# A change to a kernel

A Trainium2 kernel in raw Bass. Each change is traced through the code before it is run; then its result is given, and at the end why.

## The inputs

From the reference program:

~~~python
kernel_name = 'mk_xattn_ffn_d2_seqx_r4_0a30f8'
~~~

The reference program's inputs, by name, type and shape:

~~~text
x: float32 [16, 112, 256]
ctx_1024: float32 [16, 375, 256]
mask_BxS_bk1: bool [16, 112]
L0_xattn_Wq: float32 [256, 1024]
L0_xattn_Wk: float32 [256, 1024]
L0_xattn_Wv: float32 [256, 1024]
L0_xattn_Wo: float32 [1024, 256]
L0_xattn_bo: float32 [256]
L0_ffn_gate_w: float32 [2, 256]
L0_ffn_w1: float32 [2, 256, 1024]
L0_ffn_b1: float32 [2, 1024]
L0_ffn_w2: float32 [2, 1024, 256]
L0_ffn_b2: float32 [2, 256]
L0_ffn_sw1: float32 [256, 1024]
L0_ffn_sb1: float32 [1024]
L0_ffn_sw2: float32 [1024, 256]
L0_ffn_sb2: float32 [256]
L1_ffn_weight_int8: int8 [256, 256]
L1_ffn_weight_scale: float32 [256, 1]
L1_ffn_bias: float32 [256]
~~~

## The kernel

This version passes the check below. Parts that the changes do not touch are left out, as marked.

~~~python
from contextlib import ExitStack
import concourse.bass as bass
from concourse import mybir
F32 = mybir.dt.float32
F32R = mybir.dt.float32r
BF16 = mybir.dt.bfloat16
I8 = mybir.dt.int8
U8 = mybir.dt.uint8
I32 = mybir.dt.int32
ALU = mybir.AluOpType
ACT = mybir.ActivationFunctionType
AX = mybir.AxisListType
P = 128
LN_EPS = 1e-5
# ... lines 15 to 19 left out
NORM_OPS = 13
# ... lines 21 to 25 left out
def build_program(nc, x, ctx_t, ctx_n, row_mask, wq, wk, wv, wo, bo, gate, ffn_up, ffn_b1, ffn_down, ffn_b2,
                  w_int8, w_scale, q_bias, out):
    S, B, D = x.shape
# ... lines 29 to 43 left out
    GB = 4
# ... lines 45 to 61 left out
    def is_slot(s):
        return 0 <= s < NS and SEGMENTS[s][0] == "slot"
    with ExitStack() as ctx:
        def sb(name, shape, dt=F32, stack=ctx):
            return stack.enter_context(nc.sbuf_tensor(name, shape, dt))
        def sem(name):
            return ctx.enter_context(nc.semaphore(name))
        bank = [ctx.enter_context(nc.psum_tensor(f"bank{i}", [P, 512], F32)) for i in range(8)]
        bank_b = [bank[6 + i][:, :].bitcast(BF16) for i in range(2)]
        heads_bank = [bank[6], bank[7]]
        x_all = sb("x_all", [S, B, D])
        ident = sb("ident", [P, P])
        ident_b = sb("ident_b", [P, P], BF16)
        bo_row = sb("bo_row", [S, D])
        xn_t = sb("xn_t", [P, KT, B, S])
        class Norm:
            def __init__(self, name, n):
                self.stats = sb(f"{name}_stats", [S, n, 6])
                self.moments = sb(f"{name}_moments", [S, n, 2])
                self.var = sb(f"{name}_var", [S, n])
                self.half = sb(f"{name}_half", [S, n])
                self.bits = sb(f"{name}_bits", [S, n], I32)
                self.rstd = self.bits[:, :].bitcast(F32)
                self.term = sb(f"{name}_term", [S, n])
                self.step = sem(f"{name}_step")
        norm1, norm2, norm3, norm4 = Norm("norm1", B), Norm("norm2", 2), Norm("norm3", GB), Norm("norm4", B)
        b1_col = sb("b1_col", [P, 3, MT])
        b2_part = sb("b2_part", [P, 3, KT])
        b2_col = sb("b2_col", [P, KT])
        gate_in = sb("gate_in", [P, KT, 2])
        gate_diff = sb("gate_diff", [P, KT])
        gate_row = sb("gate_row", [S, D])
        gate_work = sb("gate_work", [P, D])
        gate_rep = gate_work[:, 0:KT * S].rearrange("p (k s) -> p k s", k=KT)
        gate_sum = sb("gate_sum", [S, 2])
        upto = sb("upto", [S, S], BF16)
        ones_b = sb("ones_b", [S, P], BF16)
        ones = sb("ones", [P, 2])
        chosen = sb("chosen", [S, 2], BF16)
        chosen_sum = sb("chosen_sum", [S, 2], BF16)
        token = sb("token", [S, B])
        from_end = sb("from_end", [S, B])
        rank = sb("rank", [S, 2])
        offset = sb("offset", [S, 2])
        place = sb("place", [S, B], I32)
        place_now = sb("place_now", [S, 1], I32)
        mask_words = sb("mask_words", [S, B // 4], I32)
        mask_u8 = mask_words[:, :].bitcast(U8)
        mask_bias = sb("mask_bias", [S, B])
        neg_max = sb("neg_max", [S, HH])
        row_sum = sb("row_sum", [S, HH])
# ... lines 113 to 118 stand in the diff
        out_scale = sb("out_scale", [P, KT])
        abs_row = sb("abs_row", [P, 1])
        abs_all = sb("abs_all", [P, 1])
        x_scale_rcp = sb("x_scale_rcp", [P, 1])
        x_scale = sb("x_scale", [P, 1])
        with ExitStack() as shared:
            wo_hi, wo_lo = (sb(f"wo_{n}", [P, H // 2, D], F32R, shared) for n in ("hi", "lo"))
        stage = [sb(f"stage{i}", [P, 2048]) for i in range(2)]
        up_hi, up_lo, down_hi, down_lo = {}, {}, {}, {}
        def ffn_weights(e, stack):
            up_hi[e] = sb(f"up_hi{e}", [P, KT, HID], F32R, stack)
            up_lo[e] = sb(f"up_lo{e}", [P, KT, HID], F32R, stack)
            down_hi[e] = sb(f"down_hi{e}", [P, MT, D], F32R, stack)
            down_lo[e] = sb(f"down_lo{e}", [P, MT, D], F32R, stack)
        ffn_weights(SHARED_W, ctx)
        with ExitStack() as attn:
            wq_hi, wq_lo = up_hi[SHARED_W], up_lo[SHARED_W]
            wk_hi, wk_lo = (t[SHARED_W][:, :, :].rearrange("p m d -> p (m d)").rearrange("p (k n) -> p k n", k=KT)
                            for t in (down_hi, down_lo))
            wq_sb = sb("wq_sb", [P, KT, INNER], F32, attn)
            xq_hi, xq_lo = (sb(f"xq_{n}", [P, KT, 2 * S], F32R, attn) for n in ("hi", "lo"))
            wv_hi, wv_lo = (sb(f"wv_{n}", [P, KT, INNER], F32R, attn) for n in ("hi", "lo"))
            ctx_raw = sb("ctx_raw", [P, KT, CP], F32, attn)
            ctx_hi, ctx_lo = ([sb(f"ctx_{n}{i}", [P, KT, CP], F32R, attn) for i in range(2)] for n in ("hi", "lo"))
            k_parts, q_parts = [None, None], [None, None]
            k_parts[0] = sb("k_parts0", [P, 2, PAIRS, CP], F32R, attn)
            q_parts[0] = sb("q_parts0", [P, 2, PAIRS, 2 * S], F32R, attn)
            wo_sb = sb("wo_sb", [P, H // 2, D], F32, attn)
            k_parts[1] = sb("k_parts1", [P, 2, PAIRS, CP], F32R, attn)
            q_parts[1] = sb("q_parts1", [P, 2, PAIRS, 2 * S], F32R, attn)
            v_sb = [sb(f"v{c}", [CJ, JT, 512], F32, attn) for c in range(2)]
            probs = [sb(f"probs{i}", [S, C], F32, attn) for i in range(HH)]
            probs_t = [sb(f"probs_t{i}", [CJ, JT, S], F32, attn) for i in range(QUAD)]
            with ExitStack() as shared:
                heads_t = sb("heads_t", [P, PAIRS, S], F32, shared)
            heads_hi = sb("heads_hi", [P, PAIRS, S], F32R, attn)
        with ExitStack() as ffn:
            xs_hi, xs_lo = ([sb(f"xs_{n}{e}", [P, KT, GT], F32R, ffn) for e in range(2)] for n in ("hi", "lo"))
            ffn_weights(FIRST_W, ffn)
            ffn_weights(SECOND_W, ffn)
            hid = [sb(f"hid{i}", [P, GT], F32, ffn) for i in range(2)]
            hid_hi, hid_lo = ([sb(f"hid_{n}{i}", [P, GT], F32R, ffn) for i in range(3)] for n in ("hi", "lo"))
            y_t = sb("y_t", [P, KT, GT], F32, ffn)
            xn_more = sb("xn_more", [S, 2 * D], F32, ffn)
            xn += [xn_more[:, i * D:(i + 1) * D] for i in range(2)]
            rows_in = [sb(f"rows_in{i}", [S, GB, D], F32, ffn) for i in range(2)]
            y_rows = [sb(f"y_rows{i}", [S, 2 * D], F32, ffn) for i in range(2)]
            idle_hid = sb("idle_hid", [P, 2, MT], F32, ffn)
            idle_pair = sb("idle_pair", [P, 2, MT, 2], F32R, ffn)
            idle_row = sb("idle_row", [2, 2 * D], F32, ffn)
            b2_both = sb("b2_both", [P, KT], F32, ffn)
# ... lines 170 to 172 left out
            which = sb("which", [P, CHOSEN], I32, ffn)
# ... lines 174 to 214 left out
        weights_hi = sem("weights_hi")
        weights_split = sem("weights_split")
        ctx_loaded = sem("ctx_loaded")
        ctx_rounded = sem("ctx_rounded")
        ctx_split = sem("ctx_split")
        consts = sem("consts")
        pool_step = sem("pool_step")
        xn_ready = [sem(f"xn_ready{i}") for i in range(3)]
        xn_turned = [sem(f"xn_turned{i}") for i in range(3)]
        xn_t_ready = [sem(f"xn_t_ready{i}") for i in range(3)]
        bo_added = sem("bo_added")
        proj_ready = [sem(f"proj_ready{i}") for i in range(2)]
        proj_used = [sem(f"proj_used{i}") for i in range(2)]
        hi_ready = sem("hi_ready")
        scores_ready = sem("scores_ready")
        max_ready = sem("max_ready")
        exp_ready = sem("exp_ready")
        rcp_ready = sem("rcp_ready")
        probs_ready = sem("probs_ready")
        turned_ready = sem("turned_ready")
        probs_t_ready = [sem(f"probs_t_ready{i}") for i in range(2)]
        heads_ready = sem("heads_ready")
        heads_t_ready = sem("heads_t_ready")
        heads_split = sem("heads_split")
        wo_rounded = sem("wo_rounded")
        wo_split = sem("wo_split")
        wo_ready = sem("wo_ready")
        x_added = sem("x_added")
        gate_step = sem("gate_step")
        gate_turned = sem("gate_turned")
        gate_row_ready = sem("gate_row_ready")
        lists_ready = sem("lists_ready")
        blank_ready = sem("blank_ready")
        blanked = sem("blanked")
        gate_summed = sem("gate_summed")
        chosen_ready = sem("chosen_ready")
        counted = sem("counted")
        rank_ready = sem("rank_ready")
        place_ready = sem("place_ready")
        sum_ready = sem("sum_ready")
        scattered = sem("scattered")
        total_ready = sem("total_ready")
        which_step = sem("which_step")
        which_ready = sem("which_ready")
        idle_step = sem("idle_step")
        idle_ready = sem("idle_ready")
        b2_ready = sem("b2_ready")
        rows_loaded = [sem(f"rows_loaded{i}") for i in range(2)]
        rows_turned = sem("rows_turned")
        rows_hi = sem("rows_hi")
        y_rows_ready = sem("y_rows_ready")
        stored = [sem(f"stored{i}") for i in range(2)]
# ... lines 267 to 272 stand in the diff
        up_ready = sem("up_ready")
        relu_ready = sem("relu_ready")
        hid_rounded = sem("hid_rounded")
        hid_ready = sem("hid_ready")
        down_ready = sem("down_ready")
        y_ready = sem("y_ready")
        y_turned = sem("y_turned")
        y_added = sem("y_added")
        ring_n_loaded = [sem(f"ring_n_loaded{i}") for i in range(9)]
        ring_t_loaded = [sem(f"ring_t_loaded{i}") for i in range(9)]
        energy_ready = sem("energy_ready")
        masked_ready = sem("masked_ready")
        neg_ready = sem("neg_ready")
        p2_ready = sem("p2_ready")
        p2_turned = sem("p2_turned")
        p2_t_ready = sem("p2_t_ready")
        rcp2_ready = sem("rcp2_ready")
        mix_ready = sem("mix_ready")
        x2_added = sem("x2_added")
        scale_step = sem("scale_step")
        all_max = sem("all_max")
        out_scale_ready = sem("out_scale_ready")
        extreme_step = sem("extreme_step")
        mask_ready = sem("mask_ready")
        ratio_ready = sem("ratio_ready")
        clip_ready = sem("clip_ready")
        own_ratio_ready = sem("own_ratio_ready")
        clipped = sem("clipped")
        xi_turned = sem("xi_turned")
        xi_t_ready = sem("xi_t_ready")
        acc_ready = sem("acc_ready")
        abs_zeroed = sem("abs_zeroed")
        ident_b_ready = sem("ident_b_ready")
        out_t_ready = sem("out_t_ready")
        out_turned = sem("out_turned")
        result_ready = sem("result_ready")
        out_stored = sem("out_stored")
        block = ctx.enter_context(nc.Block())
        PAIR_UNIT, Q_UNIT, K_UNIT, V_UNIT = -1, 0, 1, 5
        COUNT_COL = D
        Y_OUT = 1
        def turn_y_stage(s):
            if s + 1 == FIRST_SLOT or s == NS - 1:
                return 4
            return 3 if s == NS - 2 else 6
        def turn_rows_stage(s):
            return 6 if s + 1 == FIRST_SLOT else 3
        def down_banks(s):
            return (bank[3], bank[4]) if s % 2 == 0 else (bank[5], bank[6])
        MISC_BANK, IDLE_BANK = bank[7], bank[6]
        def energy_bank(t):
            return bank[t % 2]
# ... lines 325 to 339 left out
        class Units:
# ... lines 341 to 359 left out
            def first(self, which):
                return next(k for step in self.steps() for k in step if k % 2 == which)
# ... lines 362 to 384 left out
        for c in range(2):
            for src, hi, lo in ((wk, wk_hi, wk_lo), (wv, wv_hi, wv_lo)):
                half = slice(512 * c, 512 * c + 512)
# ... lines 388 to 432 left out
        def _(eng):
# ... lines 434 to 438 left out
            def load_wq(c):
                half = slice(512 * c, 512 * c + 512)
# ... lines 441 to 507 left out
                r = t % NR
                if t >= NR:
                    eng.wait_ge(energy_ready, t - NR + 1)
                eng.dma_start(ring_t[r][:, :, 0:C], ctx_t[t]).then_inc(ring_t_loaded[r], 16)
                if t >= NR:
                    eng.wait_ge(mix_ready, t - NR + 1)
                eng.dma_start(ring_n[r], ctx_n[t].rearrange("(j p) d -> p j d", j=JT)).then_inc(ring_n_loaded[r], 16)
            eng.wait_ge(scattered, 16 * B)
            load_rows(0)
            load_piece(EXPERT_PIECE + 3)
            load_rows(1)
            eng.wait_ge(which_ready, 1)
            experts = [eng.value_load(which[0:1, i:i + 1], min_val=1, max_val=2) for i in range(CHOSEN)]
            load_chosen(0, experts[0])
            load_rows(2)
            load_rows(3)
            store_rows(0)
            load_chosen(1, experts[1])
            load_rows(4)
            store_rows(1)
            load_chosen(2, experts[2])
            store_rows(2)
            eng.wait_ge(weights_split, len(PIECES))
            load_ring(0)
            load_ring(1)
            eng.wait_ge(down_ready, FIRST_SLOT + SLOTS - 1)
            store_rows(3)
            load_ring(2)
            eng.wait_ge(down_ready, FIRST_SLOT + SLOTS)
            store_rows(4)
            for t in range(3, 2 + len(ring_late)):
                load_ring(t)
            eng.wait_ge(y_merged, 2)
            for t in range(2 + len(ring_late), B):
                load_ring(t)
            for i in range(NG):
                for j in range(2):
                    eng.wait_ge(result_ready, 2 * i + j + 1)
                    b = GB * i + 2 * j
                    eng.dma_start(out[:, b:b + 2, :], result[i][:, 2 * D * j:2 * D * j + 2 * D]
                                  .rearrange("s (g d) -> s g d", g=2)).then_inc(out_stored, 16)
            eng.wait_ge(out_stored, 16 * 2 * NG)
        @block.gpsimd
        def _(eng):
            eng.memset(ctx_raw[:, :, C:CP], 0.0).then_inc(consts, 1)
            eng.memset(ident[:, :], 0.0).then_inc(pool_step, 1)
            eng.wait_ge(pool_step, 1)
            eng.affine_select(out=ident[:, :], in_=ident[:, :], compare_op=ALU.not_equal, fill=1.0, base=0,
                              pattern=[[-1, P]], channel_multiplier=1).then_inc(consts, 1)
            eng.memset(ident_b[:, :], 0.0).then_inc(pool_step, 1)
            eng.wait_ge(pool_step, 2)
            eng.affine_select(out=ident_b[:, :], in_=ident_b[:, :], compare_op=ALU.not_equal, fill=1.0, base=0,
# ... lines 560 to 565 stand in the diff
            eng.memset(chosen_sum[:, :], 0.0).then_inc(lists_ready, 1)
            eng.iota(place[:, :], pattern=[[S, B]], base=0, channel_multiplier=1).then_inc(pool_step, 1)
            eng.wait_ge(pool_step, 5)
            eng.affine_select(out=upto[:, :], in_=upto[:, :], compare_op=ALU.is_ge, fill=0.0, base=0,
                              pattern=[[1, S]], channel_multiplier=-1).then_inc(lists_ready, 1)
            eng.tensor_copy(token[:, :], place[:, :]).then_inc(pool_step, 1)
            eng.wait_ge(pool_step, 6)
            eng.tensor_scalar(from_end[:, :], token[:, :], -1.0, float(ROWS), ALU.mult, ALU.add).then_inc(lists_ready, 1)
            def add_bo(b):
                eng.wait_ge(xn_ready[0], b + 1)
                eng.tensor_tensor(x_all[:, b, :], x_all[:, b, :], bo_row[:, :], ALU.add).then_inc(bo_added, 1)
            def batch(b, last=False):
                for c, u in ((0, 2 * b), (1, 2 * b + 1)):
                    for s in range(HH):
                        g = HH * u + s
                        if s == 4 and c == 1 and not last:
                            add_bo(b + 1)
                        scattering = s == 4 and c == 1 and not (isinstance(b, int) and b < 2)
                        if scattering:
                            eng.wait_ge(place_ready, b - 1)
                        eng.wait_ge(rcp_ready, g + 1)
                        eng.tensor_tensor(probs[s][:, :], probs[s][:, :], row_rcp[:, s:s + 1].broadcast_to([S, C]),
                                          ALU.mult).then_inc(probs_ready, 1)
                        if scattering:
                            scatter(b - 2, xn[1])
            def scatter(b, rows):
                to = place[:, b:b + 1] if isinstance(b, int) else place_now[:, :]
                eng.indirect_dma_start(routed, bass.IndirectOffsetOnAxis(to, 0), rows, None).then_inc(scattered, 16)
            eng.wait_ge(bo_loaded, 16)
            add_bo(0)
            batch(0)
            eng.wait_ge(blanked, 16)
            batch(1)
            with eng.Fori(2, B - 1) as b:
                batch(b)
            batch(B - 1, last=True)
            eng.wait_ge(place_ready, B - 1)
            scatter(B - 2, xn[1])
            scatter(B - 1, xn[0])
            def gather(g):
                if g >= 2:
                    eng.wait_ge(y_merged, g - 1)
                for j in range(GB):
                    b = GB * g + j
                    eng.indirect_dma_start(y_back[g % 2][:, j, :], None, answers,
                                           bass.IndirectOffsetOnAxis(place[:, b:b + 1], 0)) \
                       .then_inc(gathered[g % 2], 16)
            for h in range(2):
                eng.wait_ge(stored[h], 16 * SLOTS)
            for g in range(NG):
                gather(g)
# ... lines 617 to 623 left out
        def _(eng):
# ... lines 625 to 664 left out
            def exponential(visit, v, i):
                r = QUAD * v + i
                eng.wait_ge(max_ready, QUAD * visit + i + 1)
                eng.activation(probs[r][:, :], SCORE_BANKS[i][0:S, 0:C], ACT.Exp,
                               bias=neg_max[:, r:r + 1], accum_out=row_sum[:, r:r + 1]).then_inc(exp_ready, 1)
# ... lines 670 to 743 left out
            def normalise_group(g):
# ... lines 745 to 747 left out
                for j in range(GB):
                    eng.activation(xn[j], x_all[:, GB * g + j, :], ACT.Identity, scale=norm3.rstd[:, j:j + 1],
                                   bias=shift3[:, j:j + 1]).then_inc(xn_ready[2], 1)
# ... lines 751 to 760 left out
            def y_out(s):
# ... lines 762 to 766 left out
                for k in range(KT):
                    eng.activation(y_t[:, k, :], down_banks(s)[k][:, 0:GT], ACT.Identity, bias=output_bias(s, k)) \
# ... lines 769 to 781 left out
            def relu(s, m):
# ... lines 783 to 786 left out
                if is_slot(s) and s - FIRST_SLOT == 2 and m == 0:
                    eng.wait_ge(which_ready, 2)
                bias = hidden_bias(s, m)
                o = eng.activation(hid[n % 2][:, :], bank[n % 3][:, 0:GT], ACT.Relu, bias=bias)
                if not is_slot(s):
                    o = eng.activation(hid_hi[n % 3][:, :], bank[n % 3][:, 0:GT], ACT.Relu, bias=bias)
                o.then_inc(relu_ready, 1)
            eng.wait_ge(mask_ready, 1)
            for s in range(NS):
                for m in range(MT):
                    relu(s, m)
                    if (s, m) in SPLIT_AT:
                        i, h = SPLIT_AT[s, m]
                        if i >= CHOSEN_PIECE:
                            eng.wait_ge(down_ready, s)
                        piece_hi(i, h)
                    if s == 0 and m == 6:
                        for j in range(2):
                            tokens_out(1, B - 2 + j, bank[6][:, KT * S * j:KT * S * (j + 1)])
                    if s >= 1 and m == Y_OUT:
                        y_out(s - 1)
                    if m == turn_y_stage(s) + 1 and is_slot(s - 1):
                        y_rows_out(s - 1)
                    if m == turn_rows_stage(s) + 1 and is_slot(s + 1):
                        rows_out(s + 1)
                    if s == NS - 1 and m == 5:
                        normalise_group(0)
            group_out(0)
            y_out(NS - 1)
            def masked(t):
                eng.wait_ge(energy_ready, t + 1)
                if t >= 2:
                    eng.wait_ge(p2_turned, t - 1)
                eng.activation(energy[t % 2], energy_bank(t)[0:S, 0:C], ACT.Identity,
                               scale=XSCALE, bias=mask_bias[:, t:t + 1]).then_inc(masked_ready, 1)
            def soft(t):
                j = t % HH
                eng.wait_ge(neg_ready, t + 1)
                eng.activation(attn_p[t % 2], energy[t % 2], ACT.Exp, bias=neg_max[:, j:j + 1],
                               accum_out=row_sum[:, j:j + 1]).then_inc(p2_ready, 1)
            def attn_out(t):
                eng.wait_ge(p2_turned, t + 1)
                eng.activation(attn_t[t % 2][:, :, :], turned_bank(t)[0:CJ, 0:JT * S]
                               .rearrange("p (j s) -> p j s", j=JT), ACT.Copy).then_inc(p2_t_ready, 1)
            for t in range(B):
                masked(t)
                if t >= 1:
                    attn_out(t - 1)
                soft(t)
                if t % GB == 1 and t // GB + 1 < NG:
                    normalise_group(t // GB + 1)
# ... lines 838 to 843 stand in the diff
                for j in range(VECTOR_RATIOS[i], GB):
                    b = GB * i + j
                    o = eng.activation(ratio[i % 2][:, j * D:(j + 1) * D], x_all[:, b, :], ACT.Identity,
                                       scale=ratio_scale[:, b:b + 1], bias=ratio_shift[:, b:b + 1])
                o.then_inc(ratio_ready, 1)
            def xi_out(i):
                eng.wait_ge(xi_turned, i + 1)
                if i >= 2:
                    eng.wait_ge(acc_ready, KT * (i - 1))
                eng.activation(xi_t[i % 2][:, :, :], bank_b[i % 2][:, 0:KT * GT]
                               .rearrange("p (k t) -> p k t", k=KT), ACT.Copy).then_inc(xi_t_ready, 1)
            def answers_out(i):
                for part in (slice(0, GT),) if i < NG - 1 else (slice(0, 2 * S), slice(2 * S, GT)):
                    for k in range(KT):
                        eng.wait_ge(acc_ready, KT * i + k + 1)
                        eng.activation(out_t[i][:, k, part], bank[2 * (i % 2) + k][:, part], ACT.Identity,
                                       scale=out_scale[:, k:k + 1], bias=qb_col[:, k:k + 1]).then_inc(out_t_ready, 1)
            eng.wait_ge(scale_step, 7)
            ratios(0)
            ratios(1)
            ratios(2)
            xi_out(0)
            xi_out(1)
            eng.wait_ge(out_scale_ready, 1)
            eng.wait_ge(late_loaded, 16 * 3)
            answers_out(0)
            xi_out(2)
            answers_out(1)
            xi_out(NG - 1)
            answers_out(NG - 2)
            answers_out(NG - 1)
        @block.vector
        def _(eng):
            def piece_lo(i, h=None):
                _, hi, lo, place = PIECES[i]
                if i < FFN_PIECE:
                    eng.wait_ge(weights_hi, i + 1)
                    eng.tensor_tensor(lo, place, hi.bitcast(F32), ALU.subtract).then_inc(weights_split, 1)
                else:
                    for k in range(2) if h is None else (h,):
                        eng.wait_ge(weights_hi, hi_halves(i) + k + 1)
                        o = eng.tensor_tensor(piece_half(lo, k), piece_half(place, k), piece_half(hi, k).bitcast(F32),
                                              ALU.subtract)
                        if k == 1:
                            o.then_inc(weights_split, 1)
                        elif i == FFN_PIECE + 1:
                            o.then_inc(down_half, 1)
            def ctx_rest(b, e):
                eng.wait_ge(ctx_rounded, b + 1)
                eng.tensor_tensor(ctx_lo[e][:, :, :], ctx_raw[:, :, :], ctx_hi[e][:, :, :].bitcast(F32), ALU.subtract) \
                   .then_inc(ctx_split, 1)
            def norm_stats(norm, j, b):
                eng.bn_stats(norm.stats[:, j, :], x_all[:, b, :]).then_inc(norm.step, 1)
            def norm_moments(norm, j):
                eng.bn_aggr(norm.moments[:, j, :], norm.stats[:, j, :]).then_inc(norm.step, 1)
            def norm_op(norm, base, i, cols):
                var, half, term, bits, rstd = (t[:, cols] for t in (norm.var, norm.half, norm.term, norm.bits,
                                                                    norm.rstd))
                if i != 1:
                    eng.wait_ge(norm.step, base + i)
                if i == 0:
                    o = eng.tensor_scalar(var, norm.moments[:, cols, 1], LN_EPS, None, ALU.add)
                elif i == 1:
                    o = eng.tensor_scalar(half, norm.moments[:, cols, 1], LN_EPS, -0.5, ALU.add, ALU.mult)
                elif i == 2:
                    o = eng.tensor_scalar(bits, var.bitcast(I32), 1, None, ALU.arith_shift_right)
                elif i == 3:
                    o = eng.tensor_scalar(bits, bits, -1.0, RSQRT_MAGIC, ALU.mult, ALU.add)
                elif cols == slice(0, 1):
                    if i % 3 == 1:
                        o = eng.tensor_scalar(term, rstd, rstd, None, ALU.mult)
                    elif i % 3 == 2:
                        o = eng.tensor_scalar(term, term, half, None, ALU.mult)
                    else:
                        o = eng.tensor_scalar(rstd, term, 1.5, rstd, ALU.add, ALU.mult)
                elif i % 3 == 1:
                    o = eng.tensor_tensor(term, rstd, rstd, ALU.mult)
                elif i % 3 == 2:
                    o = eng.tensor_tensor(term, term, half, ALU.mult)
                else:
                    o = eng.scalar_tensor_tensor(out=rstd, in0=term, scalar=1.5, in1=rstd, op0=ALU.add, op1=ALU.mult)
                o.then_inc(norm.step, 1)
            def norm_batches(norm, base, first, n):
                for b in range(first, first + n):
                    norm_stats(norm, b, b)
                eng.wait_ge(norm.step, base + n)
                for b in range(first, first + n):
                    norm_moments(norm, b)
                for i in range(NORM_OPS):
                    norm_op(norm, base + 2 * n, i, slice(first, first + n))
                eng.wait_ge(norm.step, base + 2 * n + NORM_OPS)
# ... lines 935 to 952 left out
            def normalise(which, norm, b, j, dest):
                return eng.tensor_scalar(dest, x_all[:, b, :], norm.moments[:, j, 0:1],
                                         norm.rstd[:, bass.ds(j, 1)], ALU.subtract, ALU.mult) \
# ... lines 956 to 961 left out
            def pair_rest(t, e):
                eng.wait_ge(xn_t_ready[0], t + 1)
                cols = slice(e * S, (e + 1) * S)
                eng.tensor_tensor(xq_lo[:, :, cols], TOKENS_BANK[:, 0:KT * S].rearrange("p (k s) -> p k s", k=KT),
                                  xq_hi[:, :, cols].bitcast(F32), ALU.subtract).then_inc(xq_split, 1)
            def unit_lo(f, k, cf, odd):
                eng.wait_ge(hi_ready, f.hi_count(k))
                if k <= Q_UNIT:
                    ps, dest = queries(f, k, odd)
                    eng.scalar_tensor_tensor(out=dest(q_parts[cf], 1), in0=ps, scalar=SCALE,
                                             in1=dest(q_parts[cf], 0).bitcast(F32), op0=ALU.mult, op1=ALU.subtract) \
                       .then_inc(proj_used[k % 2], 1)
                else:
                    eng.tensor_tensor(k_parts[cf][:, 1, k - K_UNIT, :], bank[k % 2][:, 0:CP],
                                      k_parts[cf][:, 0, k - K_UNIT, :].bitcast(F32), ALU.subtract) \
# ... lines 977 to 983 left out
            def pair_rcp(visit, v, i):
                r = QUAD * v + i
                eng.wait_ge(exp_ready, QUAD * visit + i + 2)
                eng.reciprocal(row_rcp[:, r:r + 2], row_sum[:, r:r + 2]).then_inc(rcp_ready, 2)
# ... lines 988 to 991 left out
            def heads_rest(u):
                eng.wait_ge(heads_t_ready, u + 1)
                eng.tensor_tensor(heads_lo[:, :, :],
                                  HEADS_BANK[:, 0:PAIRS * S].rearrange("p (a s) -> p a s", a=PAIRS),
                                  heads_hi[:, :, :].bitcast(F32), ALU.subtract).then_inc(heads_split, 1)
# ... lines 997 to 1000 left out
            def split_shared(s):
# ... lines 1002 to 1005 left out
                eng.tensor_tensor(xs_lo[s % 2][:, :, :], src, xs_hi[s % 2][:, :, :].bitcast(F32), ALU.subtract) \
                   .then_inc(xs_ready, 1)
            def batch(pair, odd, first=False, last=False):
# ... lines 1009 to 1011 left out
                for c, u, project, bf, units, later_units in halves(pair, odd, last):
                    steps = later_units.steps()
                    for v in range(2):
# ... lines 1015 to 1030 left out
                        if c == 1 and v == 0 and not first and not last:
                            norm_stats(norm2, 0, b - 1)
                            eng.wait_ge(norm2.step, (2 + NORM_OPS) * (b - 1) + 1)
# ... lines 1034 to 1042 left out
                        elif half:
                            raw, hi, lo, rounded, split = attention_weights(half[0])
                            eng.wait_ge(rounded, half[1] + 1)
                            eng.tensor_tensor(piece_half(lo, half[1]), piece_half(raw, half[1]),
                                              piece_half(hi, half[1]).bitcast(F32), ALU.subtract).then_inc(split, 1)
# ... lines 1048 to 1065 left out
                        if c == 1 and not first and not last:
                            norm2_steps(b - 1, 7 * v + 4, min(7 * v + 7, NORM_OPS))
                        if c == 1 and v == 1 and not first and not last:
                            eng.wait_ge(norm2.step, (2 + NORM_OPS) * (b - 1) + 2 + NORM_OPS)
# ... lines 1070 to 1074 left out
                        if c == 0 and v == 0 and second_batch:
                            eng.wait_ge(small_loaded, 16 * SMALL_LOADS)
                            eng.tensor_tensor(gate_diff[:, :], gate_in[:, :, 1], gate_in[:, :, 0], ALU.subtract) \
# ... lines 1078 to 1094 left out
            def norm2_steps(b, start, stop):
                for i in range(start, stop):
                    norm_op(norm2, (2 + NORM_OPS) * b + 2, i, slice(0, 1))
            def norm1_steps(n):
                base, rest = 2 * GB + 2 * NORM_OPS, B - GB
# ... lines 1100 to 1104 left out
                if n == 7:
                    eng.wait_ge(norm1.step, base + rest)
                    for b in range(GB, B):
                        norm_moments(norm1, b)
                if 8 <= n <= 12:
                    for i in range(3 * (n - 8), min(3 * (n - 8) + 3, NORM_OPS)):
                        norm_op(norm1, base + 2 * rest, i, slice(GB, B))
                if n == 13:
                    eng.wait_ge(norm1.step, base + 2 * rest + NORM_OPS)
            norm_batches(norm1, 2 + NORM_OPS, 1, GB - 1)
# ... lines 1115 to 1129 left out
            eng.tensor_scalar(mask_bias[:, :], mask_u8, 1.0, NEG_BIG, ALU.subtract, ALU.mult).then_inc(mask_ready, 1)
# ... lines 1131 to 1135 left out
            LAST = slice(B - 2, B)
            def finish_attention(n):
                base = (2 + NORM_OPS) * (B - 2)
                if n == 0:
                    norm_stats(norm2, 0, B - 2)
                if n == 1:
# ... lines 1142 to 1144 left out
                    eng.wait_ge(norm2.step, base + 2)
                    for j in range(2):
                        norm_moments(norm2, j)
                if 2 <= n < 4:
                    done = 7 * (n - 2)
                    for i in range(done, min(done + 7, NORM_OPS)):
                        norm_op(norm2, base + 4, i, slice(0, 2))
                if n == 4:
                    eng.wait_ge(norm2.step, base + 4 + NORM_OPS)
# ... lines 1154 to 1164 left out
                if n == 5:
# ... lines 1166 to 1169 left out
                    eng.tensor_tensor(idle_pair[:, :, :, 1], idle_hid[:, :, :], idle_pair[:, :, :, 0].bitcast(F32),
                                      ALU.subtract).then_inc(idle_step, 1)
                if n == 6:
                    eng.tensor_tensor(offset[:, :], chosen[:, :], from_end[:, LAST], ALU.mult).then_inc(rank_ready, 1)
                    eng.wait_ge(counted, B - 1)
                    eng.tensor_tensor(rank[:, :], token[:, LAST], MISC_BANK[0:S, 0:2], ALU.subtract) \
# ... lines 1176 to 1211 left out
            def rows_rest(s):
                eng.wait_ge(rows_hi, slots_upto(s))
                for k in range(KT):
                    o = eng.tensor_tensor(xs_lo[s % 2][:, k, :], (MISC_BANK, down_banks(s)[0])[k][:, 0:GT],
                                          xs_hi[s % 2][:, k, :].bitcast(F32), ALU.subtract)
# ... lines 1217 to 1224 left out
            def norm3_base(g):
                return (2 * GB + NORM_OPS) * g
# ... lines 1227 to 1235 left out
            def norm3_moments(g):
                eng.wait_ge(norm3.step, norm3_base(g) + GB)
# ... lines 1238 to 1241 left out
            def norm3_ops(g, start, stop):
                for i in range(start, min(stop, NORM_OPS)):
                    norm_op(norm3, norm3_base(g) + 2 * GB, i, slice(0, GB))
                if stop >= NORM_OPS:
                    eng.wait_ge(norm3.step, norm3_base(g + 1))
                    eng.scalar_tensor_tensor(out=shift3[:, :], in0=norm3.moments[:, :, 0], scalar=-1.0,
                                             in1=norm3.rstd, op0=ALU.mult, op1=ALU.mult).then_inc(norm3_ready, 1)
            for s in range(NS):
                for m in range(MT):
# ... lines 1251 to 1255 left out
                    eng.tensor_tensor(hid_lo[n % 3][:, :], hid[n % 2][:, :], hid_hi[n % 3][:, :].bitcast(F32),
                                      ALU.subtract).then_inc(hid_ready, 1)
# ... lines 1258 to 1276 left out
                    if s == NS - 1:
# ... lines 1278 to 1282 left out
                        if m == 4:
                            norm3_ops(0, 5, NORM_OPS)
# ... lines 1285 to 1288 left out
                        if m == 7:
                            norm3_moments(1)
                            norm3_ops(1, 0, NORM_OPS)
# ... lines 1292 to 1296 left out
            def rcp2(t):
                eng.wait_ge(p2_ready, t + 1)
                j = t % HH
                eng.reciprocal(row_rcp[:, j:j + 1], row_sum[:, j:j + 1]).then_inc(rcp2_ready, 1)
            def update(t):
                eng.wait_ge(mix_ready, t + 1)
                eng.wait_ge(rcp2_ready, t + 1)
                j = t % HH
                eng.scalar_tensor_tensor(out=x_all[:, t, :], in0=mixed_bank(t)[0:S, 0:D],
                                         scalar=row_rcp[:, j:j + 1], in1=x_all[:, t, :],
                                         op0=ALU.mult, op1=ALU.add).then_inc(x2_added, 1)
            def largest_x(t, e):
                eng.tensor_reduce(extreme[:, e, t:t + 1], x_all[:, t, :], AX.X, (ALU.max, ALU.min)[e]) \
                   .then_inc(extreme_step, 1)
            def last_moments(t):
                eng.wait_ge(norm4.step, max(2 * t, 1))
                norm_moments(norm4, t)
            def last_stats(t):
                norm_stats(norm4, t, t)
                for e in range(2):
                    largest_x(t, e)
            for t in range(B + 2):
                if t < B:
                    largest(t)
                if t >= B:
                    eng.wait_ge(x2_added, t - 2)
                    last_stats(t - 3)
                    last_moments(t - 4)
                if t >= 2:
                    update(t - 2)
                if 1 <= t < B + 1:
                    rcp2(t - 1)
                if 3 <= t < B:
                    eng.wait_ge(x2_added, t - 2)
                    last_stats(t - 3)
                    if t >= 4:
                        last_moments(t - 4)
                if t == 1:
                    y_update(NS - 1)
                if t == 2:
                    eng.wait_ge(late_loaded, 16 * 3)
                    eng.wait_ge(down_ready, NS)
                    eng.tensor_copy(wi[:, :, :].rearrange("p k n -> p (k n)"), wi_raw).then_inc(scale_step, 1)
                if t // GB < NG - 2:
                    g = t // GB + 2
                    if t % GB == 0:
                        norm3_merge(g)
                    if t % GB == 1:
                        norm3_stats(g)
                    if t % GB == 2:
                        norm3_moments(g)
                        norm3_ops(g, 0, 5)
                    if t % GB == 3:
                        norm3_ops(g, 5, NORM_OPS)
            eng.wait_ge(x2_added, B)
# ... lines 1352 to 1374 stand in the diff
                                     in1=norm4.rstd[:, :], op0=ALU.mult, op1=ALU.mult).then_inc(scale_step, 1)
            eng.wait_ge(all_max, 1)
            eng.tensor_scalar(x_scale[:, :], abs_all[:, :], 1.0 / QMAX, QUANT_EPS, ALU.mult, ALU.max) \
               .then_inc(scale_step, 1)
            eng.wait_ge(scale_step, 4)
            eng.reciprocal(x_scale_rcp[:, :], x_scale[:, :]).then_inc(scale_step, 1)
            eng.wait_ge(scale_step, 5)
            for dest, per_token in ((ratio_scale, norm4.rstd), (ratio_shift, mean_rstd[:, :])):
                eng.tensor_scalar(dest[:, :], per_token, x_scale_rcp[0:S, 0:1], None, ALU.mult) \
                   .then_inc(scale_step, 1)
            def own_ratios(i):
                if i >= 2:
                    eng.wait_ge(clip_ready, i - 1)
                for j in range(VECTOR_RATIOS[i]):
                    b = GB * i + j
                    eng.tensor_scalar(ratio[i % 2][:, j * D:(j + 1) * D], x_all[:, b, :],
                                      norm4.moments[:, b, 0:1], ratio_scale[:, b:b + 1],
                                      ALU.subtract, ALU.mult).then_inc(own_ratio_ready, 1)
            def quantise(i):
                if VECTOR_RATIOS[i] < GB:
                    eng.wait_ge(ratio_ready, i + 1)
                eng.wait_ge(own_ratio_ready, sum(VECTOR_RATIOS[:i + 1]))
                eng.tensor_scalar(ratio[i % 2][:, :], ratio[i % 2][:, :], QMAX, -QMAX - 1.0, ALU.min, ALU.max) \
                   .then_inc(clipped, 1)
                eng.wait_ge(clipped, i + 1)
                if i >= 3:
                    eng.wait_ge(xi_turned, i - 2)
                eng.tensor_scalar(xi[i % 3][:, :, :].rearrange("s g d -> s (g d)"), ratio[i % 2][:, :],
                                  ROUND_MAGIC, ROUND_MAGIC, ALU.add, ALU.subtract).then_inc(clip_ready, 1)
            def add_answers(i):
                for h in range(2):
                    b = GB * i + 2 * h
                    eng.wait_ge(out_turned, 2 * i + h + 1)
                    eng.tensor_tensor(result[i][:, 2 * D * h:2 * D * h + 2 * D].rearrange("s (b d) -> s b d", b=2),
                                      x_all[:, b:b + 2, :], bank[4 + h][0:S, :].rearrange("s (b d) -> s b d", b=2),
                                      ALU.add).then_inc(result_ready, 1)
            eng.wait_ge(scale_step, 6)
            own_ratios(0)
            own_ratios(1)
            for i in range(NG):
                quantise(i)
                if i + 2 < NG:
                    own_ratios(i + 2)
            for i in range(NG):
                add_answers(i)
        @block.tensor
        def _(eng):
            def turn_tokens(which, b, psum, rows=None):
                eng.wait_ge(xn_ready[which], b + 1)
                rows = xn[which] if rows is None else rows
                for k in range(KT):
# ... lines 1426 to 1479 left out
            def quad_scores(visit, units, c, v, odd):
# ... lines 1481 to 1484 left out
                heads = [slice(DH * e, DH * e + DH) for e in range(2)]
# ... lines 1486 to 1893 left out
~~~

## The check

Each version is built for the chip and then run in the instruction-level simulator with its race detector on. The run must end, and the outputs must be finite and agree with the reference within bounds. A version can fail by a data race, a semaphore race, a deadlock, NaN or inf, wrong values, a read of memory that it has not written, or a refusal by the build. The simulator fills memory that was never written with NaN and refuses most reads of bytes that still belong to an earlier tile. The race detector takes semaphore waits and drains, with what follows from them, as order. Queue order serves between TensorE's matmuls and transposes, except in the row-tile case below; on another engine it does not order a compute instruction's write after an earlier compute instruction's read, whatever the distance. It also counts as data races, when nothing orders them, two engines on one PSUM bank and 32-partition quadrant, reads included; two matmuls from different row tiles of one tiling mode into one bank and quadrant; and two Pool instructions in which different Q7 cores both read or both write the same 16 partitions, the cores being counted from each operand's start partition. A wait on an engine's compute instruction covers its earlier compute instructions. Most reads of SBUF or PSUM bytes last written under another tensor's name are refused, padding included.

## Change 1, to the kernel above

~~~diff
--- before.py
+++ after.py
@@ -113,6 +113,7 @@
         row_rcp = sb("row_rcp", [S, HH])
         xn = [sb(f"xn{i}", [S, D])[:, :] for i in range(2)]
         extreme = sb("extreme", [S, 2, B])
+        eps_col = sb("eps_col", [S, 1])
         heads_lo = sb("heads_lo", [P, PAIRS, S], F32R)
         ws_col = sb("ws_col", [P, KT])
         qb_col = sb("qb_col", [P, KT])
@@ -267,6 +268,7 @@
         gathered = [sem(f"gathered{i}") for i in range(2)]
         y_merged = sem("y_merged")
         norm3_ready = sem("norm3_ready")
+        root_ready = sem("root_ready")
         late_loaded = sem("late_loaded")
         xs_step = sem("xs_step")
         xs_ready = sem("xs_ready")
@@ -560,6 +562,7 @@
                               pattern=[[-1, P]], channel_multiplier=1).then_inc(ident_b_ready, 1)
             eng.memset(xn[1], 0.0).then_inc(blank_ready, 1)
             eng.memset(abs_row[:, :], 0.0).then_inc(abs_zeroed, 1)
+            eng.memset(eps_col[:, :], LN_EPS).then_inc(abs_zeroed, 1)
             eng.memset(ones_b[:, :], 1.0).then_inc(pool_step, 1)
             eng.memset(upto[:, :], 1.0).then_inc(pool_step, 1)
             eng.memset(ones[:, :], 1.0).then_inc(lists_ready, 1)
@@ -838,6 +841,11 @@
                 if t % GB == 2 and t // GB + 1 < NG:
                     group_out(t // GB + 1)
             attn_out(B - 1)
+            eng.wait_ge(abs_zeroed, 2)
+            for cols in (slice(0, B - 4), slice(B - 4, B)):
+                eng.wait_ge(norm4.step, min(2 * cols.stop + 1, 2 * B))
+                eng.activation(norm4.var[:, cols], norm4.moments[:, cols, 1], ACT.Sqrt, bias=eps_col[0:S, 0:1]) \
+                   .then_inc(root_ready, 1)
             def ratios(i):
                 if i >= 2:
                     eng.wait_ge(clip_ready, i - 1)
@@ -1352,23 +1360,21 @@
             norm_stats(norm4, B - 1, B - 1)
             last_moments(B - 2)
             last_moments(B - 1)
-            eng.wait_ge(norm4.step, 2 * B)
-            for i in range(NORM_OPS):
-                norm_op(norm4, 2 * B, i, slice(0, B))
-                if i in (2, 4):
-                    largest_x(B - 1, i // 2 - 1)
-                if i == 10:
-                    eng.wait_ge(extreme_step, 2 * B)
-                    for e in range(2):
-                        eng.tensor_tensor(extreme[:, e, :], extreme[:, e, :], norm4.moments[:, :, 0],
-                                          ALU.subtract).then_inc(extreme_step, 1)
-            eng.wait_ge(norm4.step, 2 * B + NORM_OPS)
+            largest_x(B - 1, 0)
+            largest_x(B - 1, 1)
+            eng.wait_ge(root_ready, 2)
+            eng.reciprocal(norm4.rstd, norm4.var[:, :]).then_inc(norm4.step, 1)
+            eng.wait_ge(extreme_step, 2 * B)
+            for e in range(2):
+                eng.tensor_tensor(extreme[:, e, :], extreme[:, e, :], norm4.moments[:, :, 0], ALU.subtract) \
+                   .then_inc(extreme_step, 1)
+            eng.wait_ge(norm4.step, 2 * B + 1)
             eng.wait_ge(extreme_step, 2 * B + 2)
             for e in range(2):
                 eng.tensor_tensor(extreme[:, e, :], extreme[:, e, :], norm4.rstd[:, :], ALU.mult) \
                    .then_inc(extreme_step, 1)
             eng.wait_ge(extreme_step, 2 * B + 4)
-            eng.wait_ge(abs_zeroed, 1)
+            eng.wait_ge(abs_zeroed, 2)
             eng.tensor_reduce(abs_row[0:S, :], extreme[:, :, :], AX.XY, ALU.max, apply_absolute_value=True) \
                .then_inc(scale_step, 1)
             eng.scalar_tensor_tensor(out=mean_rstd[:, :], in0=norm4.moments[:, :, 0], scalar=-1.0,
~~~

### Trace

**Step 1. The hunks, in order.**
1. `eps_col = sb("eps_col", [S, 1])`: a new F32 buffer, one column, held on the outer stack.
2. `root_ready = sem("root_ready")`: a new semaphore.
3. Pool: `eng.memset(eps_col[:, :], LN_EPS)` increments `abs_zeroed`, whose total becomes 2.
4. ScalarE, after `attn_out(B - 1)`: a wait on `abs_zeroed` 2, then two column ranges, each with a wait on `norm4.step`, a `Sqrt` from `norm4.moments[:, cols, 1]` into `norm4.var[:, cols]`, and an increment of `root_ready`.
5. VectorE: the `norm_op` loop and the waits 2B and 2B + NORM_OPS on `norm4.step` go. `largest_x(B - 1, 0)` and `(B - 1, 1)`, a wait on `root_ready` 2, one reciprocal into `norm4.rstd`, and a wait 2B + 1 come in. The later `abs_zeroed` wait becomes 2.

**Step 2. What does `norm4.step` count at each point?**
The printed loop calls `last_stats(t - 3)` from t = 3, and `last_moments(t - 4)` from t = 4, each after the stats of the same trip.
- t = 3: stats 0, count 1.
- t = 4: stats 1 gives 2, moments 0 gives 3.
- t = 5: stats 2 gives 4, moments 1 gives 5.
- In general stats k gives 2k and moments k - 1 gives 2k + 1.
- t = B: stats B-3 and moments B-4. t = B+1: stats B-2 gives 2B-4, moments B-3 gives 2B-3.
- After the loop: stats B-1 gives 2B-2, moments B-2 gives 2B-1, moments B-1 gives 2B.

Trips t >= B swap the place of `update`, but not the order stats, then moments.

**Step 3. Do the ScalarE waits cover the columns they read?**
For `slice(0, B - 4)` the threshold is min(2(B-4) + 1, 2B) = 2B - 7. With k = B - 4, 2k + 1 is the completion of moments B - 5, the last column of the slice. For `slice(B - 4, B)` the threshold is min(2B + 1, 2B) = 2B, which is moments B - 1. Taking B = 16 as an example, 25 covers columns 0 to 11 and 32 covers 12 to 15. Both thresholds are exact. Later moments written during the first `Sqrt` go to other columns, and the two writes to `var` are disjoint.

**Step 4. Can another increment meet those waits?**
Every increment of `norm4.step` in the printed code comes from VectorE, whose queue the Trainium skill describes (PSUM page) as strict FIFO. The new increment, to 2B + 1, is on the reciprocal, issued behind `eng.wait_ge(root_ready, 2)`. Both square roots have passed their waits by then. No ambiguous count arises.

**Step 5. Who orders the reads of `moments` once the wait 2B is gone?**
The subtract reads `norm4.moments[:, :, 0]`, last written by `norm_moments(norm4, B - 1)` on the same engine. The explicit wait has been removed, and nearby same-engine issue is no fence for a read after a write; the VectorE page measures stale reads there. The new chain is moments B-1, `norm4.step` 2B, the second `Sqrt`, `root_ready` 2, VectorE. The second `Sqrt` increments only after its wait on 2B, so VectorE's wait on 2 implies that all moments are complete. The check accepts what follows from waits as order. The removed edge is replaced transitively.

**Step 6. Is `rstd` read too early?**
The reciprocal writes `norm4.rstd` and raises the count to 2B + 1. Both the multiply of `extreme` and the `mean_rstd` instruction come after `eng.wait_ge(norm4.step, 2 * B + 1)`. The old constant 2B + 13 belonged to the thirteen removed increments, and its printed wait has been changed with them. `ratio_scale` follows through later VectorE instructions, and ScalarE's `ratios` wait for `scale_step` 7. Any wait on `norm4.step` in the left-out lines cannot be judged.

**Step 7. Does `extreme_step` still add up?**
Each `last_stats` gives two increments, so batches 0 to B-2 give 2B - 2. The two moved calls give 2B, after the printed `eng.wait_ge(x2_added, B)`, so `x_all[:, B - 1, :]` is complete. The wait 2B comes before the in-place subtracts, which make 2B + 2. That is waited for before the multiplies, which make 2B + 4, waited for before `tensor_reduce`. All increments are present and the in-place reads are fenced.

**Step 8. Can ScalarE and VectorE wait on each other?**
ScalarE now stops for 2B, which needs `update(B - 1)`, hence `mix_ready` B and `rcp2_ready` B. What ScalarE supplies to those, `soft(B - 1)` and `attn_out(B - 1)`, stands before the new wait. VectorE's `rcp2(B - 1)` is at t = B and `update(B - 1)` at t = B + 1, both before `root_ready`. The visible post-loop code before that wait asks for nothing that ScalarE issues later. `ratios(0)` came after `scale_step` 7 already, so it was no supplier of this chain. The Pool memset behind `abs_zeroed` sits in its opening setup. No cycle closes in the printed code.

**Step 9. Are the operands legal and initialised?**
`eps_col` is wholly written, [S, 1], by Pool into SBUF, and ScalarE waits for `abs_zeroed` 2, so the bias is covered under its own name. A `[P, 1]` SBUF bias is an ordinary activation operand. The input steps two elements along the free dimension, which is legal. `norm4.var` is fully covered by the two slices before the reciprocal, which waits for both. `norm4.rstd` is the F32 view of `norm4.bits`, so its readers use the tensor that was written. No PSUM operand is involved.

**Step 10. Are the values the same?**
The ScalarE page gives func(scale * in + bias), so the result is sqrt(var + 1e-5), and its reciprocal is the former rstd. The old form was a shift-and-Newton approximation of the same number. The page warns of a loose budget for sqrt but reports at most 58 ULP over [1, 2), a relative error of a few millionths. That can flip a rare rounding at a quantisation boundary by one step, a small risk. It also says the compiler back end loads the table before each activation that needs it, so Exp followed by Sqrt is not a wrong-table fault.

**Step 11. Space and remaining names.**
Growth is one 4-byte column with its padding and one semaphore; the SBUF total cannot be formed from the printed lines. Making VectorE's `abs_zeroed` wait 2 is harmless, as Pool supplies both.

**Step 12. Weighing.**
No fault was found. The riskiest access is the VectorE read of `norm4.moments` and `norm4.var` after its own wait was removed; `eng.wait_ge(root_ready, 2)` closes it, through ScalarE's wait for 2B. What remains is the accuracy of Sqrt at rounding boundaries and the unprinted lines. The forecast is that the version passes.

Verdict before the run: it passes the check (chance of passing: 88 in 100).

### Result

The version passed the check. It also gave the right result on a Trainium2 chip.

## Why change 1 passed

A near version failed with a data race:

~~~text
RaceCondition: Single-core race (core 0)
READ(norm4_moments) without proper synchronization with prior op WRITE(norm4_moments) which is DVE instruction #1572, but this READ is only synchronized with DVE instructions through #1569.
Prior Instruction I-3849 : DVE BNStatsAggregate wait:S[norm4_step]>=22 out=[dt.float32@norm4_moments_set+22:[[32, 112], [1, 2]]] in=[dt.float32@norm4_stats_set+66:[[96, 112], [1, 6]]]  update:S[norm4_step]++1
[cut]
~~~

From that version to this one:

~~~diff
--- before.py
+++ after.py
@@ -844,5 +844,5 @@
             eng.wait_ge(abs_zeroed, 2)
             for cols in (slice(0, B - 4), slice(B - 4, B)):
-                eng.wait_ge(norm4.step, 2 * cols.stop)
+                eng.wait_ge(norm4.step, min(2 * cols.stop + 1, 2 * B))
                 eng.activation(norm4.var[:, cols], norm4.moments[:, cols, 1], ACT.Sqrt, bias=eps_col[0:S, 0:1]) \
                    .then_inc(root_ready, 1)
~~~

The weakest place is the first `Sqrt`, which starts while VectorE is still adding columns. The message gives rows of 32 floats for `norm4_moments`, so B is 16 and `slice(0, B - 4)` reads columns 0 to 11. `last_stats(t - 3)` runs before `last_moments(t - 4)`, so for k from 1 to 15 stats k raise `norm4.step` to 2k and moments k - 1 to 2k + 1. Column 11 is therefore complete only at 25, which `min(2 * cols.stop + 1, 2 * B)` demands; for the last slice it gives 32, the count after moments 15.

The near version waited for `2 * cols.stop`, that is 24, which stats 12 reach. The named write, at offset 22 with wait 22, is moments 11. Its number, 1572, lies three past 1569: stats 12, two `largest_x`, then the aggregate. The reading instruction is cut off, but only the first `Sqrt` has another threshold in the near version, 24 against 25 (the second has 32 in both), so it is the first `Sqrt`.

The rule, from the message and the stated check: a read must be ordered after a compute instruction's completed write by a wait whose count includes it or a later compute instruction of its engine, by an explicit drain, or by what follows from these. The removed VectorE wait for 2B is replaced through `eng.wait_ge(root_ready, 2)`, since the second `Sqrt` waits for 32.

The trace in hindsight. The forecast was right. Step 3 decided it, on the count in step 2: 25 covers columns 0 to 11 and 32 covers 12 to 15. The message's offset 22 and wait 22 agree with moments 11, the gap from 1569 to 1572 fits its place after stats 12, and the row of 32 floats agrees with B = 16. The result settles the doubts of step 10, on Sqrt accuracy, and of step 11, on space, for this check; the chip run also gave the right result. Step 6 left any unseen wait on `norm4.step` open, and the pass shows that none stopped the run. Step 11 formed no total because lines are left out.

To carry over. When another engine starts to read columns before their producer has finished, list the interleaved increments of the shared counter in issue order and check that the threshold counts the write of the last column read, not the increment just before it.
